# A change to a kernel

A Trainium2 kernel in raw Bass. Each change is traced through the code before it is run; then its result is given, and at the end why.

## The inputs

From the reference program:

~~~python
kernel_name = 'mk_adj_ffn_d2_adj_r2_f9a2c1'
~~~

The reference program's inputs, by name, type and shape:

~~~text
x: float32 [1354, 256]
adj: float32 [1354, 1354]
L0_gnn_weight: float32 [256, 256]
L0_gnn_bias: float32 [256]
L0_ffn_gate_w: float32 [8, 256]
L0_ffn_w1: float32 [8, 256, 128]
L0_ffn_b1: float32 [8, 128]
L0_ffn_w2: float32 [8, 128, 256]
L0_ffn_b2: float32 [8, 256]
L0_ffn_sw1: float32 [256, 256]
L0_ffn_sb1: float32 [256]
L0_ffn_sw2: float32 [256, 256]
L0_ffn_sb2: float32 [256]
L1_gnn_W: float32 [256, 256]
L1_ffn_Wq: float32 [256, 256]
L1_ffn_bq: float32 [256]
L1_ffn_Wk: float32 [256, 256]
L1_ffn_bk: float32 [256]
L1_ffn_Wv: float32 [256, 256]
L1_ffn_bv: float32 [256]
L1_ffn_Wo: float32 [256, 256]
L1_ffn_bo: float32 [256]
L1_ffn_g1: float32 [256]
L1_ffn_beta1: float32 [256]
L1_ffn_g2: float32 [256]
L1_ffn_beta2: float32 [256]
L1_ffn_Wg: float32 [256, 8]
L1_ffn_bg: float32 [8]
L1_ffn_W1: float32 [8, 256, 1024]
L1_ffn_b1: float32 [8, 1024]
L1_ffn_W2: float32 [8, 1024, 256]
L1_ffn_b2: float32 [8, 256]
~~~

## The kernel

This version passes the check below. Parts that the changes do not touch are left out, as marked.

~~~python
import numpy as np
import concourse.bass as bass
from concourse import mybir
from contextlib import ExitStack
F32 = mybir.dt.float32
F32R = mybir.dt.float32r
BF16 = mybir.dt.bfloat16
I32 = mybir.dt.int32
U32 = mybir.dt.uint32
ALU = mybir.AluOpType
ACT = mybir.ActivationFunctionType
AX = mybir.AxisListType
P = 128
R = 1354
D = 256
H2 = D // P
T = (R + P - 1) // P
LAST = R - (T - 1) * P
NC = 3
CW = 452
RW = NC * CW
G = (T + 1) // 2
E0, F0, S0 = 8, 128, 256
HEADS, DH = 8, 32
PAIRS = HEADS // 2
KA = 3 * DH
E1, HID = 8, 1024
FC = HID // P
SLOTS = (R + E1 * (P - 1)) // P
BLOB = 2 * H2 * HID + FC + D
NORM_EPS = 1e-8
LN_EPS = 1e-5
def rows(t):
    return P if t < T - 1 else LAST
def cols(t):
    return slice(t * P, t * P + rows(t))
def chunk(c):
    return slice(c * CW, (c + 1) * CW)
def build(nc, x, adjT, w_gnn, b_gnn, gate_wT, w1, b1T, w2, b2, sw1, sb1T, sw2, sb2, w_gnn1T,
          wq, bqT, wk, bkT, wv, bv, wo, bo, g1, beta1, g2, beta2, wg, bg, blob, out):
    ctx = ExitStack()
    with ctx:
        def sb(name, shape, dt=F32):
            return ctx.enter_context(nc.sbuf_tensor(name, shape, dt))
        def sem(name):
            return ctx.enter_context(nc.semaphore(name))
        ps = ctx.enter_context(nc.psum_tensor("ps", [P, 8, 512], F32))
# ... lines 48 to 50 left out
        xn = sb("xn", [P, T, D])
        xT = sb("xT", [P, H2, RW])
# ... lines 53 to 66 left out
        def sbp(name, shape, dt=F32):
            return phase.enter_context(nc.sbuf_tensor(name, shape, dt))
# ... lines 69 to 75 left out
        NE = 2
# ... lines 77 to 80 left out
        EX = E0 + S0 // F0
# ... lines 82 to 97 left out
        wq_s, wk_s, wv_s, wo_s = (sbp(f"w{n}_s", [P, H2, D]) for n in "qkvo")
        bq_s, bk_s = (sbp(f"b{n}_s", [P, H2]) for n in "qk")
        bv_s, bo_s, g1_s, beta1_s = (sbp(f"{n}_s", [P, D]) for n in ("bv", "bo", "g1", "beta1"))
        pr32 = sbp("pr32", [P, 2, RW])
        hi = [sbp(f"{n}_hi", [P, H2, RW], F32R) for n in "qk"]
        lo = [sbp(f"{n}_lo", [P, H2, RW], F32R) for n in "qk"]
        NA = 3
        aug = [sbp(f"{n}_aug", [KA + 1, NA, 2, RW], F32R) for n in "qk"]
        va = sbp("va", [P, T, D])
        ones32 = sbp("ones32", [P, DH])
        NPT = 2
        pt = sbp("pt", [P, NPT, 2, CW])
        acc = sbp("acc", [P, 2, CW])
        rec = sbp("rec", [2 * DH, CW])
        mxp = sbp("mxp", [P, 2, T, 2])
# ... lines 113 to 116 left out
        wg_s = sbp("wg_s", [P, H2, E1])
# ... lines 118 to 120 left out
        before = sbp("before", [P, P], BF16)
# ... lines 122 to 138 left out
        NW = 4
        TL = 3
# ... lines 141 to 146 left out
        xs_d = nc.dram_tensor("xs_scratch", [SLOTS * P, D], F32).ap()
        ys_d = nc.dram_tensor("ys_scratch", [SLOTS * P, D], F32).ap()
# ... lines 149 to 158 left out
            def __init__(self, n):
                self.n, self.tiles = n, n * T
            def wait_tile(self, eng, t):
                eng.wait_ge(ln_done, self.tiles + t + 1)
        class Turn:
            def __init__(self, n):
                self.n, self.groups, self.half = n, n * G, n * G // 2
            def wait_group(self, eng, g):
                eng.wait_ge(turn_even, self.half + g // 2 + 1)
                if g:
                    eng.wait_ge(turn_odd, self.half + (g + 1) // 2)
# ... lines 170 to 217 left out
        tx3 = Turn(3)
        s_dup = sem("pad_columns_doubled")
        s_pr = sem("projection_ready")
        s_pb = sem("projection_biased")
        s_hi = sem("hi_part_ready")
        s_lo = sem("lo_part_ready")
        s_v = sem("v_projected")
        s_vb = sem("v_biased")
        s_aug = [sem(f"pair_operands_{n}") for n in range(NA)]
        s_s1 = sem("scores_for_max_ready")
        s_mx = sem("score_maxima_ready")
        s_neg = sem("negated_maxima_ready")
        s_mt = sem("maxima_turned")
        s_mc = sem("maxima_copied")
# ... lines 232 to 235 left out
        s_ac = sem("head_outputs_copied")
        s_rc = sem("row_sums_inverted")
        s_cx = sem("head_outputs_normalised")
# ... lines 239 to 243 left out
        s_t = sem("moe_input_ready")
# ... lines 245 to 247 left out
        tx4 = Turn(4)
        s_l1 = sem("moe_logits_ready")
# ... lines 250 to 272 left out
        def ln_std(act, s, eps=LN_EPS):
            act.wait_ge(ln_mean, s.tiles + T)
            act.activation(std[:], mv[:, :, 1], ACT.Sqrt, bias=eps_s[:]).then_inc(ln_dev, 1)
        def ln_steps(v, s, src, dst, before=None):
            for t in range(T + 1):
                if t < T:
                    if before:
                        before(t)
                    v.bn_stats(st[:, t, :], src[:, t, :]).then_inc(ln_stats, 1)
                if t:
                    v.wait_ge(ln_stats, s.tiles + t)
                    v.bn_aggr(mv[:, t - 1, :], st[:, t - 1, :]).then_inc(ln_mean, 1)
            v.wait_ge(ln_dev, s.n + 1)
            v.reciprocal(rstd[:], std[:]).then_inc(ln_inv, 1)
            v.wait_ge(ln_inv, s.n + 1)
            for t in range(T):
                v.tensor_scalar(dst[:, t, :], src[:, t, :], mv[:, t, 0:1], rstd[:, t:t + 1],
                                ALU.subtract, ALU.mult).then_inc(ln_done, 1)
        def turn_pe(pe, s, src, ready, banks, before=0):
            for g in range(G):
                pe.wait_ge(ready, before + min(2 * g + 2, T))
                if g >= len(banks):
                    s.wait_group(pe, g - len(banks))
                b = ps[:, banks[g % len(banks)], :].rearrange("p (k c) -> p k c", k=H2)
                for t in range(2 * g, min(2 * g + 2, T)):
                    for k in range(H2):
                        m = pe.transpose(b[:, k, (t - 2 * g) * P:(t - 2 * g) * P + rows(t)],
                                         src[0:rows(t), t, k * P:(k + 1) * P], ident[0:rows(t), 0:rows(t)])
                m.then_inc(turn_turned, 1)
        def turn_copy(eng, s, dst, banks, odd):
            for g in range(odd, G, 2):
                n = sum(rows(t) for t in range(2 * g, min(2 * g + 2, T)))
                eng.wait_ge(turn_turned, s.groups + g + 1)
                b = ps[:, banks[g % len(banks)], :].rearrange("p (k c) -> p k c", k=H2)
                o = dst[:, :, 2 * g * P:2 * g * P + n]
                if odd:
                    eng.tensor_copy(o, b[:, :, 0:n]).then_inc(turn_odd, 1)
                else:
                    eng.activation(o, b[:, :, 0:n], ACT.Copy).then_inc(turn_even, 1)
        def group(g):
            return range(2 * g, min(2 * g + 2, T))
        def gshape(ap, g):
            return ap.rearrange("p (t d) -> p t d", t=2)[0:rows(2 * g), 0:len(group(g)), :]
        def project(pe, src, wait_group, w, done, banks, freed):
            for g in range(G):
                wait_group(pe, g)
                if g >= len(banks):
                    pe.wait_ge(freed, 2 * (g - len(banks) + 1))
                for t in group(g):
                    for k in range(H2):
                        m = pe.matmul(half(banks[g % len(banks)], t)[0:rows(t), :], src[:, k, cols(t)], w[:, k, :],
                                      start=(k == 0), stop=(k == H2 - 1))
                m.then_inc(done, 1)
        def half(bank, t):
            return ps[:, bank, (t % 2) * D:(t % 2 + 1) * D]
        def route(v):
            v.wait_ge(s_lg, 1)
            v.wait_ge(s_init, 5)
            d = ps[:, 4, 0:E0 * T].rearrange("p (t e) -> p t e", e=E0)
            v.tensor_copy(lg[:, 0:T - 1, :], d[:, 0:T - 1, :])
            v.tensor_copy(lg[0:LAST, T - 1, :], d[0:LAST, T - 1, :]).then_inc(s_r, 1)
            v.wait_ge(s_r, 1)
            v.tensor_reduce(mx[:], lg[:], AX.X, ALU.max).then_inc(s_r, 1)
            v.wait_ge(s_r, 2)
            v.tensor_tensor(lg[:], lg[:], mx[:].unsqueeze(2).to_broadcast([P, T, E0]), ALU.subtract).then_inc(s_r, 1)
            v.wait_ge(s_er, 1)
            v.tensor_reduce(z[:], lg[:], AX.X, ALU.add).then_inc(s_r, 1)
            v.wait_ge(s_r, 4)
            v.reciprocal(z[:], z[:]).then_inc(s_r, 1)
            v.wait_ge(s_r, 5)
            v.tensor_tensor(lg[:], lg[:], z[:].unsqueeze(2).to_broadcast([P, T, E0]), ALU.mult).then_inc(s_r, 1)
            v.wait_ge(s_r, 6)
            for t in range(T):
                v.max(top[:, t, :], lg[:, t, :]).then_inc(s_top, 1)
            for t in range(T):
                v.wait_ge(s_top, t + 1)
                v.max_index(topi[:, t, :], top[:, t, :], lg[:, t, :]).then_inc(s_top, 1)
            v.tensor_reduce(z[:], top[:, :, 0:2], AX.X, ALU.add).then_inc(s_r, 1)
            v.wait_ge(s_r, 7)
            v.tensor_scalar(z[:], z[:], 1e-20, None, ALU.add).then_inc(s_r, 1)
            v.wait_ge(s_r, 8)
            v.reciprocal(z[:], z[:]).then_inc(s_r, 1)
            v.wait_ge(s_r, 9)
            v.tensor_tensor(top[:, :, 0:2], top[:, :, 0:2], z[:].unsqueeze(2).to_broadcast([P, T, 2]), ALU.mult).then_inc(s_r, 1)
            v.wait_ge(s_top, 2 * T)
            v.tensor_copy(topf[:], topi[:, :, 0:2]).then_inc(s_r, 1)
            v.wait_ge(s_r, 11)
            io = iota8[:].unsqueeze(1).to_broadcast([P, T, E0])
            first, second = (topf[:, :, a:a + 1].to_broadcast([P, T, E0]) for a in range(2))
            share1, share2 = (top[:, :, a:a + 1].to_broadcast([P, T, E0]) for a in range(2))
            cw = comb[:, :, 0:E0]
            v.tensor_tensor(cw, io, first, ALU.is_equal).then_inc(s_r, 1)
            v.tensor_tensor(pick[:], io, second, ALU.is_equal).then_inc(s_r, 1)
            v.wait_ge(s_r, 13)
            v.tensor_tensor(cw, cw, share1, ALU.mult).then_inc(s_r, 1)
            v.tensor_tensor(pick[:], pick[:], share2, ALU.mult).then_inc(s_r, 1)
            v.wait_ge(s_r, 15)
            v.tensor_tensor(cw, cw, pick[:], ALU.add).then_inc(s_comb, 1)
            v.wait_ge(s_comb, 1)
        @block.sync
        def _(sp):
# ... lines 374 to 395 left out
            for b_s, b in ((bq_s, bqT), (bk_s, bkT)):
                sp.dma_start(b_s[:], b).then_inc(s_aw, 16)
            for b_s, b in ((bv_s, bv), (bo_s, bo), (g1_s, g1), (beta1_s, beta1)):
                sp.dma_start(b_s[:], b.to_broadcast([P, D])).then_inc(s_aw, 16)
            sp.wait_ge(s_c4, 1)
            sp.dma_start(xs_d.rearrange("(s p) d -> p s d", p=P), zero[:].unsqueeze(1).to_broadcast([P, SLOTS, D])).then_inc(s_zd, 16)
            def pair_operands(p):
                own = slice(p * DH, (p + 1) * DH)
                for src, dst in (((hi[0], hi[0], lo[0]), aug[0]), ((hi[1], lo[1], hi[1]), aug[1])):
                    for r in range(3):
                        sp.dma_start(dst[r * DH:(r + 1) * DH, p % NA, :, :].bitcast(F32), src[r][own, :, :].bitcast(F32))\
                            .then_inc(s_aug[p % NA], 16)
            def maxima_row(n):
                p, h = n // 2, n % 2
                sp.wait_ge(s_mc, n + 1)
                row = aug[0][KA:KA + 1, p % NA, h, :].bitcast(F32)
                sp.dma_start(row[:, 0:(T - 1) * P].rearrange("a (t c) -> a t c", c=P), mT[0:T - 1, h, :].bitcast(F32)).then_inc(s_mr[p % NA], 16)
                sp.dma_start(row[:, (T - 1) * P:RW], mT[T - 1:T, h, 0:RW - (T - 1) * P].bitcast(F32)).then_inc(s_mr[p % NA], 16)
            sp.wait_ge(s_hi, 4)
            sp.wait_ge(s_lo, 4)
            for p in range(NA):
                pair_operands(p)
            for n in range(4):
                maxima_row(n)
            for p in range(NA, PAIRS):
                sp.wait_ge(s_pv, NC * T * (p - NA + 1))
                pair_operands(p)
            for n in range(4, HEADS):
                maxima_row(n)
            sp.wait_ge(s_o, G)
            sp.dma_start(wg_s[:], wg.rearrange("(k p) e -> p k e", p=P)).then_inc(s_ew, 16)
            sp.dma_start(bg_s[:], bg.to_broadcast([P, E1])).then_inc(s_ew, 16)
            sp.dma_start(g2_s[:], g2.to_broadcast([P, D])).then_inc(s_ew, 16)
            sp.dma_start(beta2_s[:], beta2.to_broadcast([P, D])).then_inc(s_ew, 16)
            sp.wait_ge(s_sl, 1)
            def expert(n):
                if n >= NW:
                    sp.wait_ge(s_y, n - NW + 1)
                e = sp.value_load(sloti[0:1, n:n + 1], min_val=0, max_val=E1 - 1)
                sp.dma_start(wexp[:, n % NW, :], blob[bass.ds(e, 1), :, :].rearrange("a p n -> (a p) n")).then_inc(s_w[n % NW], 16)
            for n in range(NW):
                expert(n)
            sp.wait_ge(s_sc, 16 * T)
            for n in range(TL):
                own = slice(n * SLOTS // TL, (n + 1) * SLOTS // TL)
                sp.dma_start(xg[:, own, :], xs_d.rearrange("(s p) d -> p s d", p=P)[:, own, :]).then_inc(s_xg[n], 16)
            for n in range(NW, SLOTS):
                expert(n)
            sp.wait_ge(s_x4, T)
            sp.dma_start(out[0:(T - 1) * P, :].rearrange("(t p) d -> p t d", p=P), xt[:, 0:T - 1, :]).then_inc(s_out, 16)
            sp.dma_start(out[(T - 1) * P:R, :], xt[0:LAST, T - 1, :]).then_inc(s_out, 16)
            sp.wait_ge(s_out, 32)
        @block.gpsimd
        def _(pool):
            pool.memset(xt[:, T - 1, :], 0.0).then_inc(s_pad, 1)
            pool.memset(xT[:, :, R:RW], 0.0).then_inc(s_pad, 1)
            pool.memset(hT[:, :, R:RW], 0.0).then_inc(s_pad, 1)
            pool.memset(adj[:, :, R:RW], 0.0).then_inc(s_pad, 1)
# ... lines 454 to 468 left out
            for t in range(T):
                ln0.wait_tile(pool, t)
                pool.tensor_tensor(xt[0:rows(t), t, :], xt[0:rows(t), t, :], b_gnn_s[0:rows(t), :], ALU.add).then_inc(s_xb, 1)
            for j in range(T - 1):
                pool.wait_ge(s_e, NC * (j + 1))
                if j == 0:
                    pool.tensor_copy(esum[:], ee[:, 0, :]).then_inc(s_es, 1)
                else:
                    pool.wait_ge(s_es, j)
                    pool.tensor_tensor(esum[:], esum[:], ee[:, j % NE, :], ALU.add).then_inc(s_es, 1)
            pool.wait_ge(s_e, NC * T)
            for t in range(T):
                a = adj[0:rows(t), t, cols(t)]
                pool.tensor_tensor(a, a, ident[0:rows(t), 0:rows(t)], ALU.add).then_inc(s_self, 1)
            pool.wait_ge(s_p2, 1)
            pool.wait_ge(s_rl, T)
            pool.memset(ones32[:], 1.0).then_inc(s_c3, 1)
            pool.wait_ge(s_c3, 1)
            pool.memset(aug[1][KA:KA + 1, :, :, :].bitcast(F32), 1.0).then_inc(s_c3, 1)
            pool.wait_ge(s_c3, 2)
            pool.memset(mxp[:, :, T - 1, :], 0.0).then_inc(s_c3, 1)
            pool.wait_ge(s_aw, 16 * 10)
            for t in range(T):
                ln3.wait_tile(pool, t)
                pool.tensor_tensor(ht[:, t, :], xn[:, t, :], bo_s[:], ALU.add).then_inc(s_xo, 1)
            for t in range(T):
                pool.wait_ge(s_gain, t + 1)
                pool.tensor_tensor(xn[:, t, :], xn[:, t, :], beta1_s[:], ALU.add).then_inc(s_t, 1)
            pool.memset(valid[:], 1.0).then_inc(s_c4, 1)
            pool.memset(before[:], 1.0).then_inc(s_c4, 1)
            pool.memset(onesb[:], 1.0).then_inc(s_c4, 1)
            pool.memset(lower[:], 1.0).then_inc(s_c4, 1)
            pool.iota(starts[:], [[P, SLOTS]], base=0, channel_multiplier=0, allow_small_or_imprecise_dtypes=True).then_inc(s_c4, 1)
            pool.wait_ge(s_c4, 5)
            pool.affine_select(out=valid[:], in_=valid[:], compare_op=ALU.is_ge, fill=0.0, base=R - 1, pattern=[[-P, T]],
# ... lines 504 to 509 left out
            pool.wait_ge(s_pos, 1)
            pool.wait_ge(s_t, T)
            for t in range(T):
                pool.indirect_dma_start(xs_d, bass.IndirectOffsetOnAxis(ap=posi[0:rows(t), t:t + 1], axis=0),
                                        xn[0:rows(t), t, :], None).then_inc(s_sc, 16)
            for n in range(SLOTS):
                pool.wait_ge(s_y, n + 1)
                pool.dma_start(ys_d[n * P:(n + 1) * P, :], yg[:, n % 2, :]).then_inc(s_ys[n % 2], 16)
            for q in range(2):
                pool.wait_ge(s_ys[q], 16 * (SLOTS // 2))
            for t in range(T):
                pool.indirect_dma_start(moe[0:rows(t), t, :], None, ys_d,
                                        bass.IndirectOffsetOnAxis(ap=posi[0:rows(t), t:t + 1], axis=0)).then_inc(s_ga2, 16)
            for t in range(T):
                pool.wait_ge(s_gain2, 2 * t + 2)
                pool.tensor_tensor(xt[0:rows(t), t, :], xt[0:rows(t), t, :], ht[0:rows(t), t, :], ALU.add).then_inc(s_x4, 1)
        HB = (4, 5, 6, 7)
        SIMB = (6, 7)
        @block.tensor
        def _(pe):
# ... lines 530 to 534 left out
            def sim(j):
                for c in range(NC):
                    n = NC * j + c
                    if n >= 2:
                        pe.wait_ge(s_exp, n - 1)
                    else:
                        pe.wait_ge(s_ss, T)
                    for k in range(H2):
                        m = pe.matmul(ps[0:rows(j), SIMB[n % 2], 0:CW], hT[:, k, cols(j)], hT[:, k, chunk(c)],
                                      start=(k == 0), stop=(k == H2 - 1))
                    m.then_inc(s_sim, 1)
# ... lines 546 to 571 left out
            def up(e):
                for c in range(NC):
                    if e:
                        pe.wait_ge(s_hid, NC * (e - 1) + c + 1)
                    for k in range(H2):
                        m = pe.matmul(ps[:, c, 0:CW], w1_s[:, e, k, :], xT[:, k, chunk(c)], start=(k == 0), stop=(k == H2 - 1))
                    m.then_inc(s_up, 1)
# ... lines 579 to 611 left out
            def both_copied(eng, g):
                eng.wait_ge(s_ga, 1)
                eng.wait_ge(s_gv, 1)
# ... lines 615 to 622 left out
            pe.wait_ge(s_aw, 16 * 10)
            tx3.wait_group(pe, G - 1)
            pe.wait_ge(s_dup, 1)
            pe.wait_ge(s_rl, T)
            for u, (w_s, k2) in enumerate(((wq_s, 0), (wq_s, 1), (wk_s, 0), (wk_s, 1))):
                if u >= 2:
                    pe.wait_ge(s_pb, u - 1)
                for c in range(NC):
                    for k in range(H2):
                        m = pe.matmul(ps[:, 3 * (u % 2) + c, 0:CW], w_s[:, k, k2 * P:(k2 + 1) * P], xT[:, k, chunk(c)],
                                      start=(k == 0), stop=(k == H2 - 1))
                m.then_inc(s_pr, 1)
            project(pe, xT, tx3.wait_group, wv_s, s_v, (6, 7), s_vb)
            def rows2(i):
                return slice(i * P, min((i + 1) * P, RW))
            def max_scores(u):
                n, i = u // T, u % T
                p, h = n // 2, n % 2
                if i == 0:
                    pe.wait_ge(s_aug[p % NA], 16 * 6 * (p // NA + 1))
                    if n:
                        pe.wait_ge(s_mc, n)
                    else:
                        pe.wait_ge(s_vb, T)
                        pe.wait_ge(s_pb, 4)
                w = rows2(i)
                for c in range(NC):
                    if u and c == 0:
                        pe.wait_ge(s_mx, 2 * (u - 1) + 1)
                    if u and c == 2:
                        pe.wait_ge(s_mx, 2 * u)
                    m = pe.matmul(ps[0:w.stop - w.start, 5 + c, 0:CW], aug[0][0:KA, p % NA, h, w], aug[1][0:KA, p % NA, h, chunk(c)],
                                  start=True, stop=True)
                    if c:
                        m.then_inc(s_s1, 1)
                if i == T - 1:
                    pe.wait_ge(s_neg, n + 1)
                    pe.transpose(ps[0:T, 5, 0:P], nm[:, h, :], ident[:]).then_inc(s_mt, 1)
            def scores(n):
                p, c, k = n // (NC * T), n // T % NC, n % T
                if n % (NC * T) == 0:
                    pe.wait_ge(s_mr[p % NA], 64 * (p // NA + 1))
                    pe.wait_ge(s_c3, 3)
                    if n == 0:
                        pe.wait_ge(s_pb, 4)
                if n >= 2:
                    pe.wait_ge(s_p, n - 1)
                for h in range(2):
                    m = pe.matmul(ps[0:rows(k), 1 + 2 * (n % 2) + h, 0:CW], aug[1][:, p % NA, h, cols(k)], aug[0][:, p % NA, h, chunk(c)],
                                  start=True, stop=True)
                m.then_inc(s_s2, 1)
            def values(n):
                p, k = n // (NC * T), n % T
                pe.wait_ge(s_p, n + 1)
                if k == 0 and n:
                    pe.wait_ge(s_ac, n // T)
                for a in range(4):
                    w = va[0:rows(k), k, (2 * p + a) * DH:(2 * p + a + 1) * DH] if a < 2 else ones32[0:rows(k), :]
                    m = pe.matmul(ps[DH * a:DH * (a + 1), 0, 0:CW], w, pt[0:rows(k), n % NPT, a % 2, :],
                                  start=(k == 0), stop=(k == T - 1))
                m.then_inc(s_pv, 1)
            for u in range(2 * T):
                max_scores(u)
            u, N = 2 * T, PAIRS * NC * T
            scores(0)
            for n in range(N):
                p = n // (NC * T)
                while u < HEADS * T and u < 2 * T * (p + 1) + (n % (NC * T) + 2) * 2 // 3:
                    max_scores(u)
                    u += 1
                if n + 1 < N:
                    scores(n + 1)
                values(n)
            def heads_ready(eng, g):
                eng.wait_ge(s_cx, NC * PAIRS)
            project(pe, cT, heads_ready, wo_s, s_o, (1, 2, 3, 4, 5, 6), s_u)
            turn_pe(pe, tx4, xn, s_t, (0, 1))
            tx4.wait_group(pe, G - 1)
            pe.wait_ge(s_ew, 64)
            pe.wait_ge(s_u, T)
            for t in range(T):
                for k in range(H2):
                    m = pe.matmul(ps[0:rows(t), 4, E1 * t:E1 * (t + 1)], xT[:, k, cols(t)], wg_s[:, k, :],
                                  start=(k == 0), stop=(k == H2 - 1))
            m.then_inc(s_l1, 1)
            pe.wait_ge(s_oh, 1)
            pe.wait_ge(s_c4, 9)
            for t in range(T + 1):
                o = ps[:, 5, E1 * t:E1 * (t + 1)]
                for j in range(t):
                    m = pe.matmul(o, onesb[:], ohb[:, j, :], start=(j == 0), stop=(t == T and j == T - 1))
# ... lines 714 to 716 left out
            def slot_turn(n):
                pe.wait_ge(s_xg[n * TL // SLOTS], 16)
                if n >= 2:
                    pe.wait_ge(s_gc, n - 1)
                for k in range(H2):
                    m = pe.transpose(ps[:, n % 2, k * P:(k + 1) * P], xg[:, n, k * P:(k + 1) * P], ident[:])
                m.then_inc(s_gt, 1)
            def slot_up(n):
                pe.wait_ge(s_w[n % NW], 16 * (n // NW + 1))
                pe.wait_ge(s_gc, n + 1)
                w = wexp[:, n % NW, 0:H2 * HID].rearrange("p (k f) -> p k f", k=H2)
# ... lines 728 to 736 left out
            def slot_down(n):
                if n >= 2:
                    pe.wait_ge(s_y, n - 1)
                w = wexp[:, n % NW, H2 * HID:2 * H2 * HID].rearrange("p (c d) -> p c d", c=FC)
                for f in range(FC):
                    pe.wait_ge(s_fg, FC * n + f + 1)
                    m = pe.matmul(ps[:, 6 + n % 2, 0:D], hid[:, n % 2, f, :], w[:, f, :], start=(f == 0), stop=(f == FC - 1))
                m.then_inc(s_f2, 1)
# ... lines 745 to 754 left out
        def _(act):
# ... lines 756 to 782 left out
            for e in range(EX):
                for c in range(NC):
                    act.wait_ge(s_up, NC * e + c + 1)
                    if e >= 2:
                        act.wait_ge(s_dn, G * (e - 1))
                    act.activation(ee[:, e % 2, chunk(c)], ps[:, c, 0:CW], ACT.Relu, bias=b1_s[:, e:e + 1]).then_inc(s_hid, 1)
            act.wait_ge(s_init, 5)
            act.wait_ge(s_ct, 1)
            for c in range(NC):
                n = min(512, R - 512 * c)
                act.activation(combT[0:E0, 512 * c:512 * c + n], ps[0:E0, c, 0:n], ACT.Copy).then_inc(s_cc, 1)
            act.wait_ge(s_dg, T)
            act.activation(dgs[:], dg[:], ACT.Sqrt).then_inc(s_dgs, 1)
            ln_std(act, ln2)
            act.wait_ge(s_g, 1)
            act.activation(hT[:, 0, :].rearrange("p (c w) -> p c w", c=NC), ps[:, 0:NC, 0:CW], ACT.Copy).then_inc(s_ga, 1)
            act.wait_ge(s_ds, 1)
            for t in range(T):
# ... lines 801 to 809 left out
            for u in range(4):
                act.wait_ge(s_pr, u + 1)
                if u >= 2:
                    act.wait_ge(s_lo, u - 1)
                act.activation(pr32[:, u % 2, :].rearrange("p (c w) -> p c w", c=NC), ps[:, 3 * (u % 2):3 * (u % 2) + 3, 0:CW],
                               ACT.Identity, bias=(bq_s, bk_s)[u // 2][:, u % 2:u % 2 + 1]).then_inc(s_pb, 1)
            N = PAIRS * NC * T
            for n in range(N + 1):
                if n < N:
                    act.wait_ge(s_s2, n + 1)
                    if n >= NPT:
                        act.wait_ge(s_pv, n - NPT + 1)
                    k = n % T
                    b = 1 + 2 * (n % 2)
                    act.activation(pt[0:rows(k), n % NPT, :, :], ps[0:rows(k), b:b + 2, 0:CW], ACT.Exp, scale=DH ** -0.5).then_inc(s_p, 1)
                if n and n % T == 0:
                    m = n // T - 1
                    act.wait_ge(s_pv, n)
                    if m >= 2:
                        act.wait_ge(s_cx, m - 1)
                    act.activation(acc[:, m % 2, :], ps[:, 0, 0:CW], ACT.Copy).then_inc(s_ac, 1)
            ln_std(act, ln4)
            turn_copy(act, tx4, xT, (0, 1), 0)
            for n in range(SLOTS):
                bias = wexp[:, n % NW, 2 * H2 * HID:2 * H2 * HID + FC]
                for f in range(FC):
                    if f % (FC // 2) == 0:
                        act.wait_ge(s_f1, 2 * n + f // (FC // 2) + 1)
                        if n >= 2:
# ... lines 839 to 843 left out
        def _(v):
# ... lines 845 to 847 left out
            v.wait_ge(s_nm, 1)
            v.tensor_scalar(norm[:], norm[:], NORM_EPS, None, ALU.max).then_inc(s_rn, 1)
            v.wait_ge(s_rn, 1)
            v.reciprocal(rnorm[:], norm[:]).then_inc(s_rn, 1)
            v.wait_ge(s_rn, 2)
            for t in range(T):
                v.tensor_scalar(hn[:, t, :], ht[:, t, :], rnorm[:, t:t + 1], None, ALU.mult).then_inc(s_hn, 1)
            turn_copy(v, th, hT, (0, 1, 2, 3), 1)
            for j in range(T):
                if j < 3:
                    v.wait_ge(s_adj[j >= 2], 16 * (T - 2) if j >= 2 else 32)
                if j >= NE:
                    v.wait_ge(s_agg, j - NE + 1)
# ... lines 861 to 878 left out
            for e in range(EX):
                for g in range(G):
                    v.wait_ge(s_dn, G * e + g + 1)
                    for t in group(g):
                        if e:
                            v.wait_ge(s_x2, T * (e - 1) + t + 1)
                        v.scalar_tensor_tensor(out=xt[0:rows(t), t, :], in0=half(4 + (G * e + g) % 4, t)[0:rows(t), :],
                                               scalar=comb[0:rows(t), t, e:e + 1], in1=xt[0:rows(t), t, :],
                                               op0=ALU.mult, op1=ALU.add).then_inc(s_x2, 1)
            v.wait_ge(s_self, T)
            for t in range(T):
                v.tensor_tensor_reduce(hn[0:rows(t), t, 0:rows(t)], adj[0:rows(t), t, cols(t)], ident[0:rows(t), 0:rows(t)],
                                       1.0, 0.0, ALU.mult, ALU.add, dg[0:rows(t), t:t + 1]).then_inc(s_dg, 1)
            ln_steps(v, ln2, xt, xn, before=lambda t: v.wait_ge(s_x2, T * (EX - 1) + t + 1))
            v.wait_ge(s_dgs, 1)
            v.reciprocal(dscale[:], dgs[:]).then_inc(s_ds, 1)
            v.wait_ge(s_g, 1)
            v.tensor_copy(hT[:, 1, :].rearrange("p (c w) -> p c w", c=NC), ps[:, NC:2 * NC, 0:CW]).then_inc(s_gv, 1)
            for t in range(T):
                v.wait_ge(s_rl, t + 1)
                v.tensor_tensor(xt[0:rows(t), t, :], xt[0:rows(t), t, :], hn[0:rows(t), t, :], ALU.add).then_inc(s_x3, 1)
            ln_steps(v, ln3, xt, xn, before=lambda t: v.wait_ge(s_x3, t + 1))
            turn_copy(v, tx3, xT, (6, 7), 1)
            v.wait_ge(turn_odd, tx3.half + G // 2)
            v.tensor_copy(xT[:, :, R:RW], xT[:, :, R - 1:R].to_broadcast([P, H2, RW - R])).then_inc(s_dup, 1)
            for u in range(4):
                v.wait_ge(s_pb, u + 1)
                v.tensor_copy(hi[u // 2][:, u % 2, :], pr32[:, u % 2, :]).then_inc(s_hi, 1)
                v.wait_ge(s_hi, u + 1)
                v.tensor_tensor(lo[u // 2][:, u % 2, :], pr32[:, u % 2, :], hi[u // 2][:, u % 2, :].bitcast(F32), ALU.subtract)\
                    .then_inc(s_lo, 1)
            for t in range(T):
                v.wait_ge(s_v, t // 2 + 1)
                v.tensor_tensor(va[0:rows(t), t, :], half(6 + t // 2 % 2, t)[0:rows(t), :], bv_s[0:rows(t), :], ALU.add).then_inc(s_vb, 1)
            def maxima(u):
                n, i = u // T, u % T
                w = min((i + 1) * P, RW) - i * P
                if u == 0:
                    v.wait_ge(s_c3, 3)
                if i == 0 and n >= 2:
                    v.wait_ge(s_neg, n - 1)
                v.wait_ge(s_s1, 2 * u + 1)
                v.tensor_reduce(mxp[0:w, n % 2, i, 0:1], ps[0:w, 5:7, 0:CW], AX.XY, ALU.max).then_inc(s_mx, 1)
                v.wait_ge(s_s1, 2 * u + 2)
                v.tensor_reduce(mxp[0:w, n % 2, i, 1:2], ps[0:w, 7, 0:CW], AX.X, ALU.max).then_inc(s_mx, 1)
                if i == T - 1:
                    v.wait_ge(s_mx, 2 * u + 2)
                    if n >= 2:
                        v.wait_ge(s_mt, n - 1)
                    v.tensor_reduce(nm[:, n % 2, :], mxp[:, n % 2, :, :], AX.X, ALU.max, negate=True).then_inc(s_neg, 1)
                    v.wait_ge(s_mt, n + 1)
                    if n >= 2:
                        q = n // 2 - 1
                        v.wait_ge(s_mr[q % NA], 64 * (q // NA + 1))
                    v.tensor_copy(mT[:, n % 2, :], ps[0:T, 5, 0:P]).then_inc(s_mc, 1)
            def normalise(m):
                p, c = m // NC, m % NC
                v.wait_ge(s_ac, m + 1)
                if m:
                    v.wait_ge(s_cx, m)
                v.reciprocal(rec[:], acc[2 * DH:4 * DH, m % 2, :]).then_inc(s_rc, 1)
                v.wait_ge(s_rc, m + 1)
                o = p % 2 * 2 * DH
                v.tensor_tensor(cT[o:o + 2 * DH, p // 2, chunk(c)], acc[0:2 * DH, m % 2, :], rec[:], ALU.mult).then_inc(s_cx, 1)
            for u in range(2 * T):
                maxima(u)
            u, N = 2 * T, PAIRS * NC * T
            for n in range(N):
                p = n // (NC * T)
                while u < HEADS * T and u < 2 * T * (p + 1) + (n % (NC * T) + 2) * 2 // 3:
                    maxima(u)
                    u += 1
                if n % T == 2 and n > T:
                    normalise(n // T - 1)
            normalise(N // T - 1)
            def add_attention(t):
                if t % 2 == 0:
                    v.wait_ge(s_o, t // 2 + 1)
                    v.wait_ge(s_xo, T)
                v.tensor_tensor(ht[0:rows(t), t, :], half(1 + t // 2, t)[0:rows(t), :], ht[0:rows(t), t, :], ALU.add).then_inc(s_u, 1)
                v.wait_ge(s_u, t + 1)
            ln_steps(v, ln4, ht, xn, before=add_attention)
            for t in range(T):
                ln4.wait_tile(v, t)
                v.tensor_tensor(xn[:, t, :], xn[:, t, :], g1_s[:], ALU.mult).then_inc(s_gain, 1)
            turn_copy(v, tx4, xT, (0, 1), 1)
            v.wait_ge(s_l1, 1)
            v.wait_ge(s_ew, 64)
            d = ps[:, 4, 0:E1 * T].rearrange("p (t e) -> p t e", e=E1)
            v.tensor_tensor(lg[:, 0:T - 1, :], d[:, 0:T - 1, :], bg_s[:].unsqueeze(1).to_broadcast([P, T - 1, E1]), ALU.add).then_inc(s_k, 1)
            v.tensor_tensor(lg[0:LAST, T - 1, :], d[0:LAST, T - 1, :], bg_s[0:LAST, :], ALU.add).then_inc(s_k, 1)
            v.wait_ge(s_k, 2)
            for t in range(T):
                v.max(top[:, t, :], lg[:, t, :]).then_inc(s_k2, 1)
            for t in range(T):
                v.wait_ge(s_k2, t + 1)
# ... lines 975 to 981 left out
            v.wait_ge(s_k, 4)
            v.tensor_tensor(oh[:], oh[:], valid[:].unsqueeze(2).to_broadcast([P, T, E1]), ALU.mult).then_inc(s_k, 1)
            v.wait_ge(s_k, 5)
            v.tensor_copy(ohb[:], oh[:]).then_inc(s_oh, 1)
            v.wait_ge(s_rank, 1)
            v.tensor_copy(rank[:], ps[:, 5, 0:E1 * (T + 1)].rearrange("p (t e) -> p t e", e=E1)).then_inc(s_k, 1)
            v.wait_ge(s_k, 6)
            v.tensor_scalar(cnt[:], rank[:, T, :], float(P - 1), None, ALU.add).then_inc(s_k, 1)
            v.wait_ge(s_k, 7)
            v.tensor_scalar(cnt[:], cnt[:], 7, 7, ALU.arith_shift_right, ALU.logical_shift_left).then_inc(s_k, 1)
# ... lines 992 to 1025 left out
            def add_moe(t):
                v.wait_ge(s_ga2, 16 * T)
                v.tensor_tensor(ht[0:rows(t), t, :], moe[0:rows(t), t, :], xn[0:rows(t), t, :], ALU.add).then_inc(s_u2, 1)
                v.wait_ge(s_u2, t + 1)
# ... lines 1030 to 1055 left out
def kernel(**inputs):
    import concourse.bacc as bacc
    from concourse.bass_utils import run_bass_kernel_spmd
    nc = bacc.Bacc("TRN2", target_bir_lowering=False, num_devices=1)
    arrays, args = {}, []
    for name, a in layout({k: np.asarray(v) for k, v in inputs.items()}).items():
        arrays[f"in_{name}"] = a
        args.append(nc.dram_tensor(f"in_{name}", a.shape, mybir.dt.from_np(a.dtype), kind="ExternalInput").ap())
    args.append(nc.dram_tensor("out_x", (R, D), F32, kind="ExternalOutput").ap())
    build(nc, *args)
    r = run_bass_kernel_spmd(nc, [arrays], core_ids=[0])
    return r.results[0]["out_x"]
~~~

## The check

Each version is built for the chip and then run in the instruction-level simulator with its race detector on. The run must end, and the outputs must be finite and agree with the reference within bounds. A version can fail by a data race, a semaphore race, a deadlock, NaN or inf, wrong values, a read of memory that it has not written, or a refusal by the build. The simulator fills memory that was never written with NaN and refuses most reads of bytes that still belong to an earlier tile.

## Change 1, to the kernel above

~~~diff
--- before.py
+++ after.py
@@ -222,6 +222,7 @@
         s_hi = sem("hi_part_ready")
         s_lo = sem("lo_part_ready")
         s_v = sem("v_projected")
+        s_vc = sem("v_copied")
         s_vb = sem("v_biased")
         s_aug = [sem(f"pair_operands_{n}") for n in range(NA)]
         s_s1 = sem("scores_for_max_ready")
@@ -288,7 +289,7 @@
             for t in range(T):
                 v.tensor_scalar(dst[:, t, :], src[:, t, :], mv[:, t, 0:1], rstd[:, t:t + 1],
                                 ALU.subtract, ALU.mult).then_inc(ln_done, 1)
-        def turn_pe(pe, s, src, ready, banks, before=0):
+        def turn_pe(pe, s, src, ready, banks, before=0, after=None):
             for g in range(G):
                 pe.wait_ge(ready, before + min(2 * g + 2, T))
                 if g >= len(banks):
@@ -299,6 +300,8 @@
                         m = pe.transpose(b[:, k, (t - 2 * g) * P:(t - 2 * g) * P + rows(t)],
                                          src[0:rows(t), t, k * P:(k + 1) * P], ident[0:rows(t), 0:rows(t)])
                 m.then_inc(turn_turned, 1)
+                if after:
+                    after(g)
         def turn_copy(eng, s, dst, banks, odd):
             for g in range(odd, G, 2):
                 n = sum(rows(t) for t in range(2 * g, min(2 * g + 2, T)))
@@ -313,11 +316,11 @@
             return range(2 * g, min(2 * g + 2, T))
         def gshape(ap, g):
             return ap.rearrange("p (t d) -> p t d", t=2)[0:rows(2 * g), 0:len(group(g)), :]
-        def project(pe, src, wait_group, w, done, banks, freed):
+        def project(pe, src, wait_group, w, done, banks, freed, per=2):
             for g in range(G):
                 wait_group(pe, g)
                 if g >= len(banks):
-                    pe.wait_ge(freed, 2 * (g - len(banks) + 1))
+                    pe.wait_ge(freed, per * (g - len(banks) + 1))
                 for t in group(g):
                     for k in range(H2):
                         m = pe.matmul(half(banks[g % len(banks)], t)[0:rows(t), :], src[:, k, cols(t)], w[:, k, :],
@@ -325,6 +328,10 @@
                 m.then_inc(done, 1)
         def half(bank, t):
             return ps[:, bank, (t % 2) * D:(t % 2 + 1) * D]
+        STEPS = PAIRS * NC * T
+        def max_item(q):
+            p, r = q // (2 * NC * T), q % (2 * NC * T)
+            return [(2 * T * (p + 1) + r // 3, r % 3)] if p + 1 < PAIRS and r % 3 < 2 else []
         def route(v):
             v.wait_ge(s_lg, 1)
             v.wait_ge(s_init, 5)
@@ -399,11 +406,12 @@
                 sp.dma_start(b_s[:], b.to_broadcast([P, D])).then_inc(s_aw, 16)
             sp.wait_ge(s_c4, 1)
             sp.dma_start(xs_d.rearrange("(s p) d -> p s d", p=P), zero[:].unsqueeze(1).to_broadcast([P, SLOTS, D])).then_inc(s_zd, 16)
-            def pair_operands(p):
+            def pair_operands(p, which=(0, 1)):
                 own = slice(p * DH, (p + 1) * DH)
-                for src, dst in (((hi[0], hi[0], lo[0]), aug[0]), ((hi[1], lo[1], hi[1]), aug[1])):
+                for a in which:
+                    src = ((hi[0], hi[0], lo[0]), (hi[1], lo[1], hi[1]))[a]
                     for r in range(3):
-                        sp.dma_start(dst[r * DH:(r + 1) * DH, p % NA, :, :].bitcast(F32), src[r][own, :, :].bitcast(F32))\
+                        sp.dma_start(aug[a][r * DH:(r + 1) * DH, p % NA, :, :].bitcast(F32), src[r][own, :, :].bitcast(F32))\
                             .then_inc(s_aug[p % NA], 16)
             def maxima_row(n):
                 p, h = n // 2, n % 2
@@ -411,9 +419,11 @@
                 row = aug[0][KA:KA + 1, p % NA, h, :].bitcast(F32)
                 sp.dma_start(row[:, 0:(T - 1) * P].rearrange("a (t c) -> a t c", c=P), mT[0:T - 1, h, :].bitcast(F32)).then_inc(s_mr[p % NA], 16)
                 sp.dma_start(row[:, (T - 1) * P:RW], mT[T - 1:T, h, 0:RW - (T - 1) * P].bitcast(F32)).then_inc(s_mr[p % NA], 16)
-            sp.wait_ge(s_hi, 4)
-            sp.wait_ge(s_lo, 4)
-            for p in range(NA):
+            for a in range(2):
+                sp.wait_ge(s_hi, 2 * (a + 1))
+                sp.wait_ge(s_lo, 2 * (a + 1))
+                pair_operands(0, (a,))
+            for p in range(1, NA):
                 pair_operands(p)
             for n in range(4):
                 maxima_row(n)
@@ -433,13 +443,14 @@
                     sp.wait_ge(s_y, n - NW + 1)
                 e = sp.value_load(sloti[0:1, n:n + 1], min_val=0, max_val=E1 - 1)
                 sp.dma_start(wexp[:, n % NW, :], blob[bass.ds(e, 1), :, :].rearrange("a p n -> (a p) n")).then_inc(s_w[n % NW], 16)
-            for n in range(NW):
-                expert(n)
+            expert(0)
             sp.wait_ge(s_sc, 16 * T)
             for n in range(TL):
                 own = slice(n * SLOTS // TL, (n + 1) * SLOTS // TL)
                 sp.dma_start(xg[:, own, :], xs_d.rearrange("(s p) d -> p s d", p=P)[:, own, :]).then_inc(s_xg[n], 16)
-            for n in range(NW, SLOTS):
+                if n == 0:
+                    expert(1)
+            for n in range(2, SLOTS):
                 expert(n)
             sp.wait_ge(s_x4, T)
             sp.dma_start(out[0:(T - 1) * P, :].rearrange("(t p) d -> p t d", p=P), xt[:, 0:T - 1, :]).then_inc(s_out, 16)
@@ -491,6 +502,9 @@
             for t in range(T):
                 ln3.wait_tile(pool, t)
                 pool.tensor_tensor(ht[:, t, :], xn[:, t, :], bo_s[:], ALU.add).then_inc(s_xo, 1)
+            for t in range(T):
+                pool.wait_ge(s_vc, t // 2 + 1)
+                pool.tensor_tensor(va[0:rows(t), t, :], va[0:rows(t), t, :], bv_s[0:rows(t), :], ALU.add).then_inc(s_vb, 1)
             for t in range(T):
                 pool.wait_ge(s_gain, t + 1)
                 pool.tensor_tensor(xn[:, t, :], xn[:, t, :], beta1_s[:], ALU.add).then_inc(s_t, 1)
@@ -632,30 +646,27 @@
                         m = pe.matmul(ps[:, 3 * (u % 2) + c, 0:CW], w_s[:, k, k2 * P:(k2 + 1) * P], xT[:, k, chunk(c)],
                                       start=(k == 0), stop=(k == H2 - 1))
                 m.then_inc(s_pr, 1)
-            project(pe, xT, tx3.wait_group, wv_s, s_v, (6, 7), s_vb)
+            project(pe, xT, tx3.wait_group, wv_s, s_v, (6, 7), s_vc, 1)
             def rows2(i):
                 return slice(i * P, min((i + 1) * P, RW))
-            def max_scores(u):
+            def max_scores(u, part):
                 n, i = u // T, u % T
                 p, h = n // 2, n % 2
-                if i == 0:
+                if i == 0 and part == 0:
                     pe.wait_ge(s_aug[p % NA], 16 * 6 * (p // NA + 1))
                     if n:
                         pe.wait_ge(s_mc, n)
                     else:
-                        pe.wait_ge(s_vb, T)
+                        pe.wait_ge(s_vc, G)
                         pe.wait_ge(s_pb, 4)
                 w = rows2(i)
-                for c in range(NC):
-                    if u and c == 0:
-                        pe.wait_ge(s_mx, 2 * (u - 1) + 1)
-                    if u and c == 2:
-                        pe.wait_ge(s_mx, 2 * u)
+                if u:
+                    pe.wait_ge(s_mx, 2 * (u - 1) + part + 1)
+                for c in ((0, 1), (2,))[part]:
                     m = pe.matmul(ps[0:w.stop - w.start, 5 + c, 0:CW], aug[0][0:KA, p % NA, h, w], aug[1][0:KA, p % NA, h, chunk(c)],
                                   start=True, stop=True)
-                    if c:
-                        m.then_inc(s_s1, 1)
-                if i == T - 1:
+                m.then_inc(s_s1, 1)
+                if i == T - 1 and part == 1:
                     pe.wait_ge(s_neg, n + 1)
                     pe.transpose(ps[0:T, 5, 0:P], nm[:, h, :], ident[:]).then_inc(s_mt, 1)
             def scores(n):
@@ -673,6 +684,8 @@
                 m.then_inc(s_s2, 1)
             def values(n):
                 p, k = n // (NC * T), n % T
+                if n == 0:
+                    pe.wait_ge(s_vb, T)
                 pe.wait_ge(s_p, n + 1)
                 if k == 0 and n:
                     pe.wait_ge(s_ac, n // T)
@@ -682,29 +695,32 @@
                                   start=(k == 0), stop=(k == T - 1))
                 m.then_inc(s_pv, 1)
             for u in range(2 * T):
-                max_scores(u)
-            u, N = 2 * T, PAIRS * NC * T
+                max_scores(u, 0)
+                max_scores(u, 1)
             scores(0)
-            for n in range(N):
-                p = n // (NC * T)
-                while u < HEADS * T and u < 2 * T * (p + 1) + (n % (NC * T) + 2) * 2 // 3:
-                    max_scores(u)
-                    u += 1
-                if n + 1 < N:
+            for n in range(STEPS):
+                if n + 1 < STEPS:
                     scores(n + 1)
+                for item in max_item(2 * n):
+                    max_scores(*item)
                 values(n)
+                for item in max_item(2 * n + 1):
+                    max_scores(*item)
             def heads_ready(eng, g):
                 eng.wait_ge(s_cx, NC * PAIRS)
             project(pe, cT, heads_ready, wo_s, s_o, (1, 2, 3, 4, 5, 6), s_u)
-            turn_pe(pe, tx4, xn, s_t, (0, 1))
-            tx4.wait_group(pe, G - 1)
+            def gate(g):
+                tx4.wait_group(pe, g)
+                for t in group(g):
+                    for k in range(H2):
+                        m = pe.matmul(ps[0:rows(t), 4, E1 * t:E1 * (t + 1)], xT[:, k, cols(t)], wg_s[:, k, :],
+                                      start=(k == 0), stop=(k == H2 - 1))
+                if g == G - 1:
+                    m.then_inc(s_l1, 1)
             pe.wait_ge(s_ew, 64)
             pe.wait_ge(s_u, T)
-            for t in range(T):
-                for k in range(H2):
-                    m = pe.matmul(ps[0:rows(t), 4, E1 * t:E1 * (t + 1)], xT[:, k, cols(t)], wg_s[:, k, :],
-                                  start=(k == 0), stop=(k == H2 - 1))
-            m.then_inc(s_l1, 1)
+            turn_pe(pe, tx4, xn, s_t, (0, 1, 2, 3), after=lambda g: gate(g - 1) if g else None)
+            gate(G - 1)
             pe.wait_ge(s_oh, 1)
             pe.wait_ge(s_c4, 9)
             for t in range(T + 1):
@@ -813,9 +829,11 @@
                     act.wait_ge(s_lo, u - 1)
                 act.activation(pr32[:, u % 2, :].rearrange("p (c w) -> p c w", c=NC), ps[:, 3 * (u % 2):3 * (u % 2) + 3, 0:CW],
                                ACT.Identity, bias=(bq_s, bk_s)[u // 2][:, u % 2:u % 2 + 1]).then_inc(s_pb, 1)
-            N = PAIRS * NC * T
-            for n in range(N + 1):
-                if n < N:
+            for g in range(G):
+                act.wait_ge(s_v, g + 1)
+                act.activation(va[0:rows(2 * g), 2 * g:2 * g + len(group(g)), :], gshape(ps[:, 6 + g % 2, :], g), ACT.Copy).then_inc(s_vc, 1)
+            for n in range(STEPS + 1):
+                if n < STEPS:
                     act.wait_ge(s_s2, n + 1)
                     if n >= NPT:
                         act.wait_ge(s_pv, n - NPT + 1)
@@ -829,7 +847,7 @@
                         act.wait_ge(s_cx, m - 1)
                     act.activation(acc[:, m % 2, :], ps[:, 0, 0:CW], ACT.Copy).then_inc(s_ac, 1)
             ln_std(act, ln4)
-            turn_copy(act, tx4, xT, (0, 1), 0)
+            turn_copy(act, tx4, xT, (0, 1, 2, 3), 0)
             for n in range(SLOTS):
                 bias = wexp[:, n % NW, 2 * H2 * HID:2 * H2 * HID + FC]
                 for f in range(FC):
@@ -907,19 +925,17 @@
                 v.wait_ge(s_hi, u + 1)
                 v.tensor_tensor(lo[u // 2][:, u % 2, :], pr32[:, u % 2, :], hi[u // 2][:, u % 2, :].bitcast(F32), ALU.subtract)\
                     .then_inc(s_lo, 1)
-            for t in range(T):
-                v.wait_ge(s_v, t // 2 + 1)
-                v.tensor_tensor(va[0:rows(t), t, :], half(6 + t // 2 % 2, t)[0:rows(t), :], bv_s[0:rows(t), :], ALU.add).then_inc(s_vb, 1)
-            def maxima(u):
+            def maxima(u, part):
                 n, i = u // T, u % T
                 w = min((i + 1) * P, RW) - i * P
-                if u == 0:
+                if u == 0 and part == 0:
                     v.wait_ge(s_c3, 3)
-                if i == 0 and n >= 2:
+                if i == 0 and part == 0 and n >= 2:
                     v.wait_ge(s_neg, n - 1)
-                v.wait_ge(s_s1, 2 * u + 1)
-                v.tensor_reduce(mxp[0:w, n % 2, i, 0:1], ps[0:w, 5:7, 0:CW], AX.XY, ALU.max).then_inc(s_mx, 1)
-                v.wait_ge(s_s1, 2 * u + 2)
+                v.wait_ge(s_s1, 2 * u + part + 1)
+                if part == 0:
+                    v.tensor_reduce(mxp[0:w, n % 2, i, 0:1], ps[0:w, 5:7, 0:CW], AX.XY, ALU.max).then_inc(s_mx, 1)
+                    return
                 v.tensor_reduce(mxp[0:w, n % 2, i, 1:2], ps[0:w, 7, 0:CW], AX.X, ALU.max).then_inc(s_mx, 1)
                 if i == T - 1:
                     v.wait_ge(s_mx, 2 * u + 2)
@@ -931,26 +947,33 @@
                         q = n // 2 - 1
                         v.wait_ge(s_mr[q % NA], 64 * (q // NA + 1))
                     v.tensor_copy(mT[:, n % 2, :], ps[0:T, 5, 0:P]).then_inc(s_mc, 1)
+            NR = 4
+            def invert(m, r):
+                own = slice(r * CW // NR, (r + 1) * CW // NR)
+                if r == 0:
+                    v.wait_ge(s_ac, m + 1)
+                    if m:
+                        v.wait_ge(s_cx, m)
+                v.reciprocal(rec[:, own], acc[2 * DH:4 * DH, m % 2, own]).then_inc(s_rc, 1)
             def normalise(m):
                 p, c = m // NC, m % NC
-                v.wait_ge(s_ac, m + 1)
-                if m:
-                    v.wait_ge(s_cx, m)
-                v.reciprocal(rec[:], acc[2 * DH:4 * DH, m % 2, :]).then_inc(s_rc, 1)
-                v.wait_ge(s_rc, m + 1)
+                v.wait_ge(s_rc, NR * (m + 1))
                 o = p % 2 * 2 * DH
                 v.tensor_tensor(cT[o:o + 2 * DH, p // 2, chunk(c)], acc[0:2 * DH, m % 2, :], rec[:], ALU.mult).then_inc(s_cx, 1)
             for u in range(2 * T):
-                maxima(u)
-            u, N = 2 * T, PAIRS * NC * T
-            for n in range(N):
-                p = n // (NC * T)
-                while u < HEADS * T and u < 2 * T * (p + 1) + (n % (NC * T) + 2) * 2 // 3:
-                    maxima(u)
-                    u += 1
-                if n % T == 2 and n > T:
+                maxima(u, 0)
+                maxima(u, 1)
+            for n in range(STEPS):
+                for q in (2 * n, 2 * n + 1):
+                    for item in max_item(q):
+                        maxima(*item)
+                if n >= T and 1 <= n % T <= NR:
+                    invert(n // T - 1, n % T - 1)
+                if n >= T and n % T == NR + 1:
                     normalise(n // T - 1)
-            normalise(N // T - 1)
+            for r in range(NR):
+                invert(STEPS // T - 1, r)
+            normalise(STEPS // T - 1)
             def add_attention(t):
                 if t % 2 == 0:
                     v.wait_ge(s_o, t // 2 + 1)
@@ -961,7 +984,7 @@
             for t in range(T):
                 ln4.wait_tile(v, t)
                 v.tensor_tensor(xn[:, t, :], xn[:, t, :], g1_s[:], ALU.mult).then_inc(s_gain, 1)
-            turn_copy(v, tx4, xT, (0, 1), 1)
+            turn_copy(v, tx4, xT, (0, 1, 2, 3), 1)
             v.wait_ge(s_l1, 1)
             v.wait_ge(s_ew, 64)
             d = ps[:, 4, 0:E1 * T].rearrange("p (t e) -> p t e", e=E1)
~~~

### Trace

**Step 1. The hunks, in order.**
- New semaphore `s_vc`.
- `turn_pe` gains `after(g)`; `project` gains `per`.
- `STEPS` and `max_item(q)` replace the catch-up `while` loops on the tensor and vector queues.
- Sync: `pair_operands` takes `which`; pair 0 is loaded after `s_hi`/`s_lo` 2, then 4 (`aug`, `s_aug[0]`). Experts 1 to 3 move behind the `xg` loads (`s_w`, `s_xg`).
- Pool: adds `bv_s` to `va` in place, counted by `s_vb`.
- Tensor: `max_scores(u, part)` is split (banks 5 and 6, then 7); `values(0)` waits for `s_vb`; the step loop is reordered; `gate(g)` is interleaved with the turn (banks 0 to 3, and 4).
- Scalar: copies V from banks 6 and 7 to `va`, counted by `s_vc`; turn banks change.
- Vector: the V add goes; `maxima(u, part)` is split; `invert` works in quarters of `rec`; turn banks change.

**Step 2. Constants.** R = 1354 gives T = 11, LAST = 74, G = 6, RW = 1356. PAIRS = 4 and NC*T = 33, so STEPS = 132. Each pair covers 66 values of q.

**Step 3. The V path.** `project(..., s_vc, 1)` waits at g = 2 for `s_vc` 1 and at g = 5 for `s_vc` 4, so the bank of group g-2 has been copied. Scalar waits `act.wait_ge(s_v, g + 1)` first. At g = 5 the copy has `rows(10)` = 74 partitions and one tile, on both sides. Does Pool read `va` too early? `pool.wait_ge(s_vc, t // 2 + 1)` covers tile t. Pool touches SBUF only, as its lack of PSUM access demands. The tensor engine's first read of `va` follows `pe.wait_ge(s_vb, T)`, and banks 6 and 7 are reused after `pe.wait_ge(s_vc, G)`. `bv_s` is among the ten loads of `s_aw`, which Pool waited for at 160. This path is ordered.

**Step 4. Pair operands.** Vector makes hi and lo in the order u = 0..3, so counts of 2 mean that both halves of q exist, and counts of 4 add k. Pair 0 still makes six DMAs, 96 on `s_aug[0]`, and the reader waits for 96. The Trainium skill's DMA page states that only the full count shows that data has landed; here the full count is awaited.

**Step 5. The split maxima.** Part 0 of u waits for `s_mx` 2u-1, the reduction of banks 5 and 6 for u-1. Part 1 waits for 2u, the reduction of bank 7. `s_s1` rises once per part, and `maxima` waits for 2u+1 and 2u+2, which agrees. At i = 10, part 1, the transpose into bank 5 waits for `s_neg` n+1, which comes after both reductions. Banks are safe.

**Step 6. The item map.** `max_item(0)` is (22, 0), `max_item(1)` is (22, 1), and `max_item(2)` is empty. In the middle, `max_item(33)` is (33, 0): head 3 begins. At the end of pair 0, `max_item(63)` is (43, 0), `max_item(64)` has r = 64, 64 // 3 = 21 and 64 % 3 = 1, so it is (43, 1); `max_item(65)` is empty. All 22 tiles in two parts are covered, and both queues use the same item order.

**Step 7. Does the last item of a pair come before its consumer?** The tensor loop now reads `scores(n + 1)`, then `max_item(2 * n)`, then `values(n)`, then `max_item(2 * n + 1)`. At n = 31: `scores(32)`, `max_item(62)` (empty), `values(31)`, `max_item(63)` = (43, 0). At n = 32: `scores(33)` first, and `max_item(64)` = (43, 1) only afterwards.

`scores(33)` has p = 1 and 33 % 33 == 0, so it meets `pe.wait_ge(s_mr[p % NA], 64 * (p // NA + 1))`, that is `s_mr[1]` >= 64. Each `maxima_row` posts two DMAs of 16, so 64 needs the rows of heads 2 and 3. `maxima_row(3)` begins with `sp.wait_ge(s_mc, 4)`.

**Step 8. Who raises `s_mc` to 4?** Vector does so in `maxima(43, 1)`, after `v.wait_ge(s_s1, 88)` and `v.wait_ge(s_mt, 4)`. The 88th `s_s1` is the matmul of `max_scores(43, 1)`, and the fourth `s_mt` is its transpose. Both stand behind `scores(33)` in the tensor engine's own stream. Could they overtake the wait? The skill's tensor page says that only weight loads are pulled ahead and that matmuls stay in program order; a wait in front of the stream is not passed by them.

The cycle is therefore: the tensor engine waits for `s_mr[1]` = 64, the sync queue for `s_mc` 4, vector for `s_s1` 88, and that for the tensor engine. `s_mr[1]` stands at 32 from head 2. The maxima ahead of the loop reach only u = 21, heads 0 and 1, so nothing else supplies head 3.

**Step 9. Did the removed loop close this?** At n = 32 it ran u up to 22 + (34 * 2) // 3 = 22 + 22 = 44, before `scores(33)`. So u = 43 was issued whole ahead of the wait. The new order loses exactly the last part.

**Step 10. Faults that could come earlier.** `invert` waits for `s_ac` m+1 and `s_cx` m at r = 0; its slices are 113 columns each, and `normalise` waits for `s_rc` 4(m+1), so `rec` and `acc` are ordered. The `acc` copy still waits for `s_cx` m-1. Before step 32 the score banks 1 to 4, bank 0 and banks 5 to 7 stay disjoint.

**Step 11. Later places, briefly.** `gate(g)` waits through `tx4.wait_group(pe, g)` and uses bank 4 after `s_u` T; the turn over banks 0 to 3 also follows that wait. Experts 1 to 3 come later but keep their slots and counts. The left-out `slot_up` lines are not needed for the finding.

**Step 12. Weighing.** The cycle at `scores(33)` depends on no timing: it is met on every schedule, and no printed access before it is unordered. The forecast is that the run stops with the tensor, sync and vector queues waiting on each other at the boundary between pairs 0 and 1.

Verdict before the run: it deadlocks (chance of passing: 2 in 100).

### Result

The version deadlocked.

~~~text
DeadlockException: Deadlock detected!
simulate(): machine quiescent with 18 timeline(s) still parked — deadlock:
  core 0 I-131: parked on SemWait { wait: SyncWait { sync_type: semaphore, id: 171, ant_name: Some("maxima_copied"), wait_mode: sem_ge_imm, wait_value: Some(4), wait_reg: None }, receive_overhead_ns: 0 }
  core 0 I-2283: parked on SemWait { wait: SyncWait { sync_type: semaphore, id: 173, ant_name: Some("maxima_row_1"), wait_mode: sem_ge_imm, wait_value: Some(64), wait_reg: None }, receive_overhead_ns: 12 }
  core 0 I-4653: parked on SemWait { wait: SyncWait { sync_type: semaphore, id: 175, ant_name: Some("scores_ready"), wait_mode: sem_ge_imm, wait_value: Some(34), wait_reg: None }, receive_overhead_ns: 4 }
  core 0 I-570: parked on SemWait { wait: SyncWait { sync_type: semaphore, id: 184, ant_name: Some("ln4_gain_applied"), wait_mode: sem_ge_imm, wait_value: Some(1), wait_reg: None }, receive_overhead_ns: 35 }
[cut]
~~~

## Trying a fix

Steps 7 and 8 found this: `maxima_row_1` 64 is the tensor queue at `scores(33)`, `maxima_copied` 4 the sync queue, `scores_ready` 34 the scalar queue. Vector's line is cut. Even items must precede `scores(n + 1)`; boundaries 65/66 and 98/99 share the slip.

~~~diff
--- before.py
+++ after.py
@@ -700,8 +700,8 @@
             scores(0)
             for n in range(STEPS):
+                for item in max_item(2 * n):
+                    max_scores(*item)
                 if n + 1 < STEPS:
                     scores(n + 1)
-                for item in max_item(2 * n):
-                    max_scores(*item)
                 values(n)
                 for item in max_item(2 * n + 1):
~~~

Items 64, 130 and 196 are the last parts of heads 3, 5 and 7, and each now precedes the scores that need its row. Item order and all counts stay the same. Vector needs only `values` of earlier steps before it serves an item at step n, so no new cycle appears. The remaining risk is a second fault later, in the gate interleaving or the expert loads, which the deadlock would have hidden; their printed waits look complete. Chance of passing: 88 in 100.

The patched version passed the check.

The pass confirms that no circular wait remains and that no second fault shows behind it in the simulator; the patched version was not run on a chip. The patch cures the fault. "Even items must precede `scores(n + 1)`" is too wide: only items 64, 130 and 196 need to. The swap at every step gives up issuing scores ahead of even items; swapping only at n = 32, 65 and 98 would do.

## Why change 1 failed

A queue cannot wait for a result that needs work standing behind that wait in the same queue. The rule comes from the in-order tensor stream in the code. Before the change, the `while` loop issued both heads of the next pair in full ahead of that pair's first `scores`. A chip would hang too, since the Trainium skill's page on debugging hangs lists an unsatisfiable set of semaphore waits as a cause.

The trace in hindsight. The forecast was right. Step 7 decided it, finding (43, 1) behind `scores(33)`, and step 8 closed the cycle. Its 88 for `s_s1` recounts correctly as 2 * 43 + 2, though the printed part of the message does not show that wait. Step 9's limit of 44 also holds.

Step 1 has a slip: "Experts 1 to 3 move behind the `xg` loads". Expert 1 follows only the first load, by `if n == 0: expert(1)`; experts 2 and 3 follow all three. It plays no part in the finding.

No step of the finding rested on left-out lines. The parts after the hang, such as `gate`, did not run in the failing version. The patched version's pass shows no failure there in the simulator.

To carry over. When work is spread over the steps of a queue, compute the step of the last item of each block and check that it stands ahead of the first wait of the same queue that needs that item's result through other engines.
